# A change to a kernel

A Trainium2 kernel in raw Bass. Each change is traced through the code before it is run; then its result is given, and at the end why.

## The kernel

This version passes the check below. Parts that the changes do not touch are left out, as marked.

~~~python
from contextlib import ExitStack, contextmanager
import concourse.bass as bass
from concourse import mybir
F32 = mybir.dt.float32
F32R = mybir.dt.float32r
I32 = mybir.dt.int32
ALU = mybir.AluOpType
ACT = mybir.ActivationFunctionType
AX = mybir.AxisListType
P = 128
D = 256
DC = D // P
TOK = 128
PAIR = 2 * TOK
# ... lines 15 to 19 left out
    def sem(name):
        made.append(nc.alloc_semaphore(name=f"{tag}_{name}"))
        return made[-1]
# ... lines 23 to 25 left out
class Own:
    def __init__(self, eng, sem):
        self.eng, self.sem, self.n = eng, sem, 0
    def link(self, ins):
        ins.then_inc(self.sem, 1)
        self.n += 1
    def wait(self):
        self.eng.wait_ge(self.sem, self.n)
    def step(self, ins):
        self.link(ins)
        self.wait()
    def clear(self):
        if self.n:
            self.wait()
# ... lines 40 to 48 left out
def rsqrt_guess(own, eng, var, v_eps, half, y):
    own.step(eng.tensor_scalar(v_eps, var, EPS, None, ALU.add))
    own.link(eng.tensor_scalar(half, v_eps, -0.5, None, ALU.mult))
    own.step(eng.tensor_scalar(y.bitcast(I32), v_eps.bitcast(I32), 1, None, ALU.logical_shift_right))
def newton(own, eng, half, y, t):
    for _ in range(3):
        own.step(eng.tensor_tensor(t, y, y, ALU.mult))
        own.step(eng.tensor_tensor(t, t, half, ALU.mult))
        own.step(eng.tensor_scalar(t, t, 1.5, None, ALU.add))
        own.step(eng.tensor_tensor(y, y, t, ALU.mult))
def cross_attention(nc, ident, gate, x_src, x_dst, ctxT, wqT, wkT, wvT, woT, bias, ln2, H, tag):
    B, _, S = ctxT.shape
    HD = wqT.shape[1]
    dh = HD // H
    C = HD // P
    HC = H // C
    G = H // 4
    S2 = S + S % 2
    SCALE = float(dh) ** -0.5
    NP = x_src.shape[0] // PAIR
    PB = NP // B
    TB = 2 * PB
    RING = 4
    MANY = H > 8
    Q_ON_DVE = C > 2
    AHEAD = 3 if ln2 else 2
    QW = C * PAIR
    xs = x_src.rearrange("(n t p) d -> n p t d", t=2, p=P)
    xd = x_dst.rearrange("(n t p) d -> n p t d", t=2, p=P)
    assert PB == RING and 4 * S <= 512 and H % 8 == 0
    with semaphores(nc, tag) as sem, ExitStack() as ctx:
        def sb(name, shape, dt=F32):
            return ctx.enter_context(nc.sbuf_tensor(f"{tag}_{name}", shape, dt))
        wq_raw = sb("wq_raw", [P, DC, HD])
        wq = [sb("wq_hi", [P, DC, HD], F32R), sb("wq_lo", [P, DC, HD], F32R)]
        wo_raw = sb("wo_raw", [P, C, D])
        wo = [sb("wo_hi", [P, C, D], F32R), sb("wo_lo", [P, C, D], F32R)]
        wk = sb("wk", [P, DC, HD])
        wv = sb("wv", [P, DC, HD])
        cx = sb("cx", [P, DC, S])
        one = sb("one", [P, 1])
        head_mask = sb("head_mask", [P, HC])
        qbias = sb("qbias", [P, C])
        kbias = sb("kbias", [P, C])
        vbias = sb("vbias", [S, HD])
        obias = sb("obias", [P, D])
        ln_sb = sb("ln_sb", [P, 2, DC])
        kt = sb("kt", [P, C, S])
        kt_part = [sb("kt_hi", [P, C, S], F32R), sb("kt_lo", [P, C, S], F32R)]
        kblk = [sb("kblk_hi", [P, C, HC, S], F32R), sb("kblk_lo", [P, C, HC, S], F32R)]
        vt = sb("vt", [S, HD])
        vpad = [sb("vpad_hi", [P, H * P + P], F32R), sb("vpad_lo", [P, H * P + P], F32R)]
        x = sb("x", [P, RING, 2, D])
        res = sb("res", [P, RING, 2, D])
        stats = sb("stats", [P, 4, 6])
        mv = sb("mv", [P, 2, 2, 2])
        rs = sb("rs", [P, 2, 4, 2])
        xn = sb("xn", [P, 2, 2, D])
        xt = sb("xt", [P, DC, PAIR])
        xt_part = [sb("xt_hi", [P, DC, PAIR], F32R), sb("xt_lo", [P, DC, PAIR], F32R)]
        qt = sb("qt", [P, C, PAIR])
        q_part = [sb("q_hi", [P, 2, C, PAIR], F32R), sb("q_lo", [P, 2, C, PAIR], F32R)]
        prob = sb("prob", [P, 2, H, S2])
        half_sum = sb("half_sum", [P, 2, H, S2 // 2])
        negmax = sb("negmax", [P, H])
        rsum = sb("rsum", [P, 2, 2, H])
        rwide = sb("rwide", [P, 2, HD])
        pt = [sb("pt_hi", [P, 2, H, PAIR], F32R), sb("pt_lo", [P, 2, H, PAIR], F32R)]
        ot = sb("ot", [P, C, PAIR])
        rt = sb("rt", [P, C, PAIR])
        o_part = [sb("o_hi", [P, C, PAIR], F32R), sb("o_lo", [P, C, PAIR], F32R)]
        ps_s = ctx.enter_context(nc.psum_tensor(f"{tag}_ps_s", [P, G, 512], F32))
        ps_t = ctx.enter_context(nc.psum_tensor(f"{tag}_ps_t", [P, 2, 512], F32))
        ps_o = ctx.enter_context(nc.psum_tensor(f"{tag}_ps_o", [P, C, PAIR], F32))
        ps_m = ctx.enter_context(nc.psum_tensor(f"{tag}_ps_m", [P, 512 * max(1, C // 2)], F32))
        def diag(v):
            step = P + dh
            return [v[0:S, c * HC * P:c * HC * P + HC * step].rearrange("s (j w) -> s j w", w=step)[:, :, 0:dh]
                    for c in range(C)]
        s_w = [sem(f"w{i}") for i in range(6)]
        s_small = sem("small")
        s_ctx = sem("ctx")
# ... lines 131 to 136 stand in the diff
        ln_done = ln2_done if ln2 else ln1
        e_xt, e_q, e_s, e_t, e_pv, e_rt, e_o, e_k, e_v = (sem(n) for n in (
            "pe_xt", "pe_q", "pe_s", "pe_t", "pe_pv", "pe_rt", "pe_o", "pe_k", "pe_v"))
        xt_raw, xt_hi, xt_lo = sem("xt_raw"), sem("s_xt_hi"), sem("s_xt_lo")
        qt_raw, q_hi, q_lo = sem("qt_raw"), sem("s_q_hi"), sem("s_q_lo")
        kt_raw, kt_hi, kt_lo, kb_hi, kb_lo = (sem(n) for n in ("s_kt", "s_kt_hi", "s_kt_lo", "s_kb_hi", "s_kb_lo"))
        vt_raw, v_hi, v_lo = sem("s_vt"), sem("s_v_hi"), sem("s_v_lo")
        d_sub, a_exp, d_r = sem("sub"), sem("exp"), sem("r")
        p_sum, r_biased = sem("p_sum"), sem("r_biased")
        t_hi, t_lo = sem("t_hi"), sem("t_lo")
        r_wide, rt_copied = sem("r_wide"), sem("rt_copied")
        o_raw, o_hi, o_lo, d_fin = sem("o_raw"), sem("s_o_hi"), sem("s_o_lo"), sem("fin")
        own_v, own_a, own_p = sem("own_v"), sem("own_a"), sem("own_p")
        def batches(eng, body, own=None):
            body(0, True)
            if own:
                own.clear()
            with eng.Fori(1, B) as b:
                body(b, False)
                if own:
                    own.clear()
        def q_low(eng, n, par):
            eng.wait_ge(q_hi, n + 1)
            eng.tensor_tensor(q_part[1][:, par, :, :], qt[:, :, :], q_part[0][:, par, :, :],
                              ALU.subtract).then_inc(q_lo, 1)
        block = ctx.enter_context(nc.Block())
        @block.sync
        def _(sp):
            def load_x(n, at):
                sp.dma_start(x[:, at % RING, :, :], xs[n]).then_inc(x_in[at % RING], 16)
            def load_ctx(b):
                sp.dma_start(cx[:, :, :], ctxT[b].rearrange("(c p) s -> p c s", p=P)).then_inc(s_ctx, 16)
            load_x(0, 0)
            load_ctx(0)
            for i, (dst, src) in enumerate(((wk, wkT), (wv, wvT), (wq_raw, wqT), (wo_raw, woT))):
                sp.dma_start(dst[:, :, :], src.rearrange("(c p) n -> p c n", p=P)).then_inc(s_w[i], 16)
            small = []
            if bias:
                bq, bk, bv, bo = bias
                small += [(qbias[:, :], bq),
                          (kbias[:, :], bk),
                          (vbias[:, :], spread(bv.rearrange("(a n) -> a n", a=1), 0, S)),
                          (obias[:, :], spread(bo.rearrange("(a n) -> a n", a=1), 0, P))]
            if ln2:
                small += [(ln_sb[:, i, :], v) for i, v in enumerate(ln2)]
            for dst, src in small:
                sp.dma_start(dst, src).then_inc(s_small, 16)
            for n in range(1, AHEAD + 1):
                load_x(n, n)
            def store(n, p):
                sp.wait_ge(d_fin, n + 1)
                sp.dma_start(xd[n], res[:, p % RING, :, :]).then_inc(x_out[p % RING], 16)
            def body(b, first, last=False):
                for p in range(PB):
                    n = PB * b + p
                    if p == 1:
                        sp.wait_ge(e_v, b + 1)
                        load_ctx(0 if last else b + 1)
                    if not first:
                        sp.wait_ge(x_out[p], 16 * b)
                    sp.dma_start(res[:, p, :, :], xs[n]).then_inc(r_in[p], 16)
                    m = p + AHEAD + 1
                    if not (first and m < RING):
                        sp.wait_ge(ln1, n + AHEAD - 2)
                    load_x(m - PB if last and m >= PB else n + AHEAD + 1, m)
                    if not (first and p < 2):
                        store(n - 2, p - 2)
            body(0, True)
            with sp.Fori(1, B - 1) as b:
                body(b, False)
            body(B - 1, False, True)
            for n in (NP - 2, NP - 1):
                store(n, n)
            for i in range(RING):
                sp.wait_ge(x_out[i], 16 * B)
                sp.wait_ge(x_in[i], 16 * len(range(i, NP + AHEAD + 1, RING)))
        @block.tensor
        def _(pe):
            def k_proj(b, t):
                pe.wait_ge(s_ctx, 16 * b + 16)
                for c in range(C):
                    for k in range(DC):
                        mm = pe.matmul(ps_m[:, c * S:(c + 1) * S], wk[:, k, c * P:(c + 1) * P], cx[:, k, :],
                                       start=k == 0, stop=k == DC - 1)
                mm.then_inc(e_k, 1)
            def v_proj():
                for k in range(DC):
                    mm = pe.matmul(ps_m[0:S, 0:HD], cx[:, k, :], wv[:, k, :], start=k == 0, stop=k == DC - 1)
# ... lines 225 to 243 left out
            def scores(n, t, T):
                par = (t // 2) % 2
                cols = slice((t % 2) * TOK, (t % 2) * TOK + TOK)
                for g in range(G):
                    per = min(HC, 4)
                    for j in range(4 // per):
                        h = 4 * g + j * per
                        c = h // HC
                        for i, (a, kk) in enumerate(split_passes(q_part, kblk)):
                            mm = pe.matmul(ps_s[:, g, j * per * S:(j + 1) * per * S], a[:, par, c, cols],
# ... lines 254 to 256 left out
            def p_transpose(T, t, half):
                pe.wait_ge(a_exp, T + 1)
                for g in range(G // 2 * half, G // 2 * (half + 1)):
# ... lines 260 to 262 left out
                    for j in range(4):
                        mm = pe.transpose(ps_t[0:S, g % 2, j * TOK:(j + 1) * TOK],
                                          prob[:, t % 2, 4 * g + j, 0:S], ident[:, :])
                    mm.then_inc(e_t, 1)
            def pv(n, par, part):
                if part == 0:
                    pe.wait_ge(t_lo, G * (2 * n + 1) + G // 2)
                elif part == 2:
                    pe.wait_ge(t_lo, G * (2 * n + 2))
                for h in range(H // 4 * part, H // 4 * (part + 1)):
                    c, j = divmod(h, HC)
                    for i, (v, a) in enumerate(split_passes(vpad, pt)):
                        mm = pe.matmul(ps_o[:, c, :], v[:, h * P:(h + 1) * P], a[:, par, h, :],
                                       start=j == 0 and i == 0, stop=j == HC - 1 and i == 2)
                if part == 3:
# ... lines 278 to 377 left out
            r_transpose(n - 1)
            pv(n - 1, (n - 1) % 2, 3)
            pe.wait_ge(rt_copied, n)
            out_proj(n - 1)
        @block.scalar
        def _(act):
            own = Own(act, own_a)
            def x_parts(n):
                act.wait_ge(e_xt, n + 1)
                if not (isinstance(n, int) and n == 0):
                    act.wait_ge(xt_lo, n)
                for c in range(DC):
                    src = ps_m[:, c * PAIR:(c + 1) * PAIR]
                    if ln2:
                        ins = act.activation(xt[:, c, :], src, ACT.Identity, bias=ln_sb[:, 1, c:c + 1],
                                             scale=ln_sb[:, 0, c:c + 1])
                    else:
                        ins = act.activation(xt[:, c, :], src, ACT.Copy)
                ins.then_inc(xt_raw, 1)
                act.wait_ge(xt_raw, n + 1)
                if not (isinstance(n, int) and n == 0):
                    act.wait_ge(e_q, n)
                act.activation(xt_part[0][:, :, :], xt[:, :, :], ACT.Copy).then_inc(xt_hi, 1)
            def q_parts(n, par):
                act.wait_ge(e_q, n + 1)
                if not (isinstance(n, int) and n == 0):
                    act.wait_ge(q_lo, n)
                for c in range(C):
                    src = ps_m[:, c * PAIR:(c + 1) * PAIR]
                    if bias:
                        ins = act.activation(qt[:, c, :], src, ACT.Identity, bias=qbias[:, c:c + 1], scale=SCALE)
                    else:
                        ins = act.activation(qt[:, c, :], src, ACT.Copy, scale=SCALE)
                ins.then_inc(qt_raw, 1)
                act.wait_ge(qt_raw, n + 1)
                act.activation(q_part[0][:, par, :, :], qt[:, :, :], ACT.Copy).then_inc(q_hi, 1)
            def k_parts(b):
                act.wait_ge(e_k, b + 1)
                if not (isinstance(b, int) and b == 0):
                    act.wait_ge(kt_lo, b)
                    act.wait_ge(kb_hi, b)
                for c in range(C):
                    src = ps_m[:, c * S:(c + 1) * S]
                    if bias:
                        ins = act.activation(kt[:, c, :], src, ACT.Identity, bias=kbias[:, c:c + 1], scale=1.0)
                    else:
                        ins = act.activation(kt[:, c, :], src, ACT.Copy)
                ins.then_inc(kt_raw, 1)
                act.wait_ge(kt_raw, b + 1)
                act.activation(kt_part[0][:, :, :], kt[:, :, :], ACT.Copy).then_inc(kt_hi, 1)
            def v_parts(b, n):
                act.wait_ge(vt_raw, b + 1)
                if n is not None:
                    act.wait_ge(e_pv, n)
                for c, dst in enumerate(diag(vpad[0])):
                    ins = act.activation(dst, vt[:, c * P:(c + 1) * P].rearrange("s (j w) -> s j w", w=dh), ACT.Copy)
                ins.then_inc(v_hi, 1)
            def prob_hi(T, par, t, half):
                for g in range(G // 2 * half, G // 2 * (half + 1)):
                    act.wait_ge(e_t, G * T + g + 1)
                    dst = pt[0][0:S, par, 4 * g:4 * g + 4, t * TOK:(t + 1) * TOK]
                    act.activation(dst, ps_t[0:S, g % 2, :].rearrange("s (h q) -> s h q", h=4),
                                   ACT.Copy).then_inc(t_hi, 1)
            def exp(T, t):
                act.wait_ge(d_sub, T + 1)
                act.activation(prob[:, t, :, 0:S], prob[:, t, :, 0:S], ACT.Exp).then_inc(a_exp, 1)
            def rt_copy(n):
                act.wait_ge(e_rt, n + 1)
                if not (isinstance(n, int) and n == 0):
                    act.wait_ge(o_raw, n)
                act.activation(rt[:, :, :], ps_m[:, 0:QW].rearrange("p (c q) -> p c q", c=C),
                               ACT.Copy).then_inc(rt_copied, 1)
            def out_hi(n):
                act.wait_ge(o_raw, n + 1)
                if not (isinstance(n, int) and n == 0):
                    act.wait_ge(e_o, n)
                act.activation(o_part[0][:, :, :], ot[:, :, :], ACT.Copy).then_inc(o_hi, 1)
            if small_n := 16 * ((4 if bias else 0) + (2 if ln2 else 0)):
                act.wait_ge(s_small, small_n)
# ... lines 457 to 463 stand in the diff
                act.activation(hi[0][:, :, :], raw[:, :, :], ACT.Copy).then_inc(w_hi, 1)
            x_parts(0)
            q_parts(0, 0)
            def body(b, first):
                for p in range(PB):
                    n = PB * b + p
                    T = 2 * n
                    one_before, two_before = not first or p >= 1, not first or p >= 2
                    if one_before:
                        if not first or p >= 3:
                            act.wait_ge(e_pv, n - 2)
                        prob_hi(T - 1, (p - 1) % 2, 1, 0)
                    if two_before:
                        out_hi(n - 2)
                    x_parts(n + 1)
                    if one_before:
                        prob_hi(T - 1, (p - 1) % 2, 1, 1)
                    if p == PB - 1:
                        k_parts(b + 1)
                    exp(T, 0)
                    if two_before:
                        act.wait_ge(e_pv, n - 1)
                    prob_hi(T, p % 2, 0, 0)
                    if not MANY:
                        exp(T + 1, 1)
                    q_parts(n + 1, (p + 1) % 2)
                    prob_hi(T, p % 2, 0, 1)
                    if one_before:
                        rt_copy(n - 1)
                    if MANY:
                        exp(T + 1, 1)
# ... lines 495 to 500 stand in the diff
            out_hi(n - 2)
            prob_hi(2 * n - 1, (n - 1) % 2, 1, 1)
            rt_copy(n - 1)
            out_hi(n - 1)
        @block.gpsimd
        def _(pool):
            own = Own(pool, own_p)
            own.link(pool.memset(one[:, :], 1.0))
            own.step(pool.memset(head_mask[:, :], 1.0))
            own.step(pool.affine_select(out=head_mask[:, :], in_=head_mask[:, :], compare_op=ALU.is_ge, fill=0.0,
                                        base=0, pattern=[[-dh, HC]], channel_multiplier=1))
            pool.affine_select(out=head_mask[:, :], in_=head_mask[:, :], compare_op=ALU.is_ge, fill=0.0,
                               base=dh - 1, pattern=[[dh, HC]], channel_multiplier=-1).then_inc(s_const, 1)
            def root(n, par):
                pool.wait_ge(stat, n + 1)
                at = slice(0, 2) if ln2 else slice(par, par + 1)
                newton(own, pool, rs[:, at, 1, :], rs[:, at, 2, :], rs[:, at, 3, :])
                pool.sem_inc(root_done, 1)
            def x_low(n):
                pool.wait_ge(xt_hi, n + 1)
                pool.tensor_tensor(xt_part[1][:, :, :], xt[:, :, :], xt_part[0][:, :, :],
                                   ALU.subtract).then_inc(xt_lo, 1)
            def o_low(n):
                pool.wait_ge(o_hi, n + 1)
                if not (isinstance(n, int) and n == 0):
                    pool.wait_ge(e_o, n)
                pool.tensor_tensor(o_part[1][:, :, :], ot[:, :, :], o_part[0][:, :, :],
                                   ALU.subtract).then_inc(o_lo, 1)
            def widen(n, par, t):
                pool.wait_ge(d_r, 2 * n + t + 1)
                if not (isinstance(n, int) and n == 0):
                    pool.wait_ge(e_rt, n)
                pool.tensor_tensor(rwide[:, t, :].rearrange("p (h w) -> p h w", w=dh),
                                   spread(rsum[:, par, t, :].unsqueeze(2), 2, dh),
                                   one[:, :].unsqueeze(2).broadcast_to([P, H, dh]), ALU.mult).then_inc(r_wide, 1)
            def k_low(b):
                pool.wait_ge(kt_hi, b + 1)
                if not (isinstance(b, int) and b == 0):
                    pool.wait_ge(kb_lo, b)
                pool.tensor_tensor(kt_part[1][:, :, :], kt[:, :, :], kt_part[0][:, :, :],
                                   ALU.subtract).then_inc(kt_lo, 1)
            def k_block_low(b, T):
                pool.wait_ge(kt_lo, b + 1)
                if T is not None:
                    pool.wait_ge(e_s, T)
                for c in range(C):
                    ins = pool.tensor_tensor(kblk[1][:, c, :, :], spread(kt_part[1][:, c, :].unsqueeze(1), 1, HC),
                                             spread(head_mask[:, :].unsqueeze(2), 2, S), ALU.mult)
                ins.then_inc(kb_lo, 1)
            def fold(T, t):
                if MANY:
                    pool.wait_ge(a_exp, T + 1)
                    if not (isinstance(T, int) and T < 2):
                        pool.wait_ge(d_r, T - 1)
                    pool.tensor_tensor(half_sum[:, t, :, :], prob[:, t, :, 0:S2 // 2], prob[:, t, :, S2 // 2:S2],
                                       ALU.add).then_inc(p_sum, 1)
            def add_bias(n, at, times):
                if bias:
                    pool.wait_ge(r_in[at], 16 * times)
                    pool.tensor_tensor(res[:, at, :, :], res[:, at, :, :], spread(obias[:, :].unsqueeze(1), 1, 2),
                                       ALU.add).then_inc(r_biased, 1)
            def v_low(b):
                pool.wait_ge(v_hi, b + 1)
                for c, (hi, lo) in enumerate(zip(diag(vpad[0]), diag(vpad[1]))):
                    ins = pool.tensor_tensor(lo, vt[:, c * P:(c + 1) * P].rearrange("s (j w) -> s j w", w=dh),
# ... lines 566 to 581 stand in the diff
                    T = 2 * n
                    one_before, two_before = not first or p >= 1, not first or p >= 2
                    if two_before:
                        o_low(n - 2)
                    if one_before:
                        widen(n - 1, (p - 1) % 2, 0)
                        fold(T - 1, 1)
                    x_low(n + 1)
                    if one_before:
                        widen(n - 1, (p - 1) % 2, 1)
                    root(n + AHEAD, (p + AHEAD) % 2)
                    if p == PB - 1:
                        k_low(b + 1)
                    fold(T, 0)
                    if not Q_ON_DVE:
                        q_low(pool, n + 1, (p + 1) % 2)
                    if p == PB - 1:
                        k_block_low(b + 1, 2 * n + 2)
                    if p == 0 and not first:
                        v_low(b)
                    if one_before:
                        add_bias(n - 1, (p - 1) % RING, b + (1 if p else 0))
            if bias:
                pool.wait_ge(s_small, 16 * 4)
                own.step(pool.tensor_scalar(obias[:, :], obias[:, :], gate, None, ALU.mult))
            own.clear()
            batches(pool, body, own)
            o_low(NP - 2)
            widen(NP - 1, (NP - 1) % 2, 0)
            fold(2 * NP - 1, 1)
            widen(NP - 1, (NP - 1) % 2, 1)
            add_bias(NP - 1, RING - 1, B)
            o_low(NP - 1)
        @block.vector
        def _(dve):
            own = Own(dve, own_v)
            def ln_stats(n, par, at, times, second=True):
                dve.wait_ge(x_in[at], 16 * times)
                second = second and ln2
                sources = [(x[:, at, :, :], par)]
                if second:
                    dve.wait_ge(ln1, n)
                    sources.append((xn[:, 1 - par, :, :], 1 - par))
                if not (isinstance(n, int) and n < 2):
                    dve.wait_ge(ln_done, n - 1)
                for i, (src, _) in enumerate(sources):
                    for t in range(2):
                        own.link(dve.bn_stats(stats[:, 2 * i + t, :], src[:, t, :]))
                own.wait()
                for i, (_, q) in enumerate(sources):
                    for t in range(2):
                        own.link(dve.bn_aggr(mv[:, q, t, :], stats[:, 2 * i + t, :]))
                own.wait()
                q = slice(0, 2) if second else slice(par, par + 1)
                rsqrt_guess(own, dve, mv[:, q, :, 1], rs[:, q, 0, :], rs[:, q, 1, :], rs[:, q, 2, :])
                dve.tensor_scalar(rs[:, q, 2, :].bitcast(I32), rs[:, q, 2, :].bitcast(I32), -1, RSQRT_MAGIC,
                                  ALU.mult, ALU.add).then_inc(stat, 1)
            def layer_norm(n, par, src, done):
                for t in range(2):
                    ins = dve.tensor_scalar(xn[:, par, t, :], src[:, t, :], mv[:, par, t, 0:1],
                                            rs[:, par, 2, t:t + 1], ALU.subtract, ALU.mult)
                ins.then_inc(done, 1)
            def layer_norm_1(n, par, at):
                dve.wait_ge(root_done, n + 1)
                if not (isinstance(n, int) and n < 2):
                    dve.wait_ge(e_xt, n - 1)
                layer_norm(n, par, x[:, at, :, :], ln1)
            def layer_norm_2(n, par):
                if ln2:
                    dve.wait_ge(root_done, n + 2)
                    layer_norm(n, par, xn[:, par, :, :], ln2_done)
            def v_bias(b):
                dve.wait_ge(e_v, b + 1)
                if not (isinstance(b, int) and b == 0):
                    dve.wait_ge(v_lo, b)
                if bias:
                    dve.tensor_tensor(vt[:, :], ps_m[0:S, 0:HD], vbias[:, :], ALU.add).then_inc(vt_raw, 1)
                else:
                    dve.tensor_copy(vt[:, :], ps_m[0:S, 0:HD]).then_inc(vt_raw, 1)
            def k_block(b, T):
                dve.wait_ge(kt_hi, b + 1)
                if T is not None:
                    dve.wait_ge(e_s, T)
                for c in range(C):
                    ins = dve.tensor_tensor(kblk[0][:, c, :, :], spread(kt_part[0][:, c, :].unsqueeze(1), 1, HC),
                                            spread(head_mask[:, :].unsqueeze(2), 2, S), ALU.mult)
                ins.then_inc(kb_hi, 1)
            sc = ps_s[:, :, 0:4 * S].rearrange("p g (h s) -> p g h s", h=4)
            def shift(T, t):
                dve.wait_ge(e_s, T + 1)
                own.step(dve.tensor_reduce(negmax[:, :].rearrange("p (g h) -> p g h", h=4), sc, AX.X, ALU.max,
                                           negate=True))
                if not (isinstance(T, int) and T < 2):
                    dve.wait_ge(e_t, G * (T - 1))
                dve.tensor_tensor(prob[:, t, :, 0:S].rearrange("p (g h) s -> p g h s", h=4), sc,
                                  spread(negmax[:, :].rearrange("p (g h) -> p g h", h=4).unsqueeze(3), 3, S),
                                  ALU.add).then_inc(d_sub, 1)
            def prob_lo(T, par, t, half):
                for g in range(G // 2 * half, G // 2 * (half + 1)):
                    dve.wait_ge(t_hi, G * T + g + 1)
                    cols = slice(t * TOK, (t + 1) * TOK)
                    dve.tensor_tensor(pt[1][0:S, par, 4 * g:4 * g + 4, cols],
                                      ps_t[0:S, g % 2, :].rearrange("s (h q) -> s h q", h=4),
                                      pt[0][0:S, par, 4 * g:4 * g + 4, cols], ALU.subtract).then_inc(t_lo, 1)
            def recip_sum(T, par, t):
                if MANY:
                    dve.wait_ge(p_sum, T + 1)
                else:
                    dve.wait_ge(a_exp, T + 1)
                own.step(dve.tensor_reduce(rsum[:, par, t, :], half_sum[:, t, :, :] if MANY else prob[:, t, :, 0:S],
                                           AX.X, ALU.add))
                dve.reciprocal(rsum[:, par, t, :], rsum[:, par, t, :]).then_inc(d_r, 1)
            def normalize(n):
                dve.wait_ge(e_pv, n + 1)
                dve.wait_ge(rt_copied, n + 1)
                if not (isinstance(n, int) and n == 0):
                    dve.wait_ge(o_lo, n)
                dve.tensor_tensor(ot[:, :, :], ps_o[:, :, :], rt[:, :, :], ALU.mult).then_inc(o_raw, 1)
            def residual(n, at, times):
                dve.wait_ge(e_o, n + 1)
                if bias:
                    dve.wait_ge(r_biased, n + 1)
                else:
                    dve.wait_ge(r_in[at], 16 * times)
                src = ps_m[:, 0:2 * D].rearrange("p (t d) -> p t d", t=2)
                dve.scalar_tensor_tensor(out=res[:, at, :, :], in0=src, scalar=gate, in1=res[:, at, :, :],
                                         op0=ALU.mult, op1=ALU.add).then_inc(d_fin, 1)
            own.link(dve.memset(rs[:, :, :, :], 1.0))
            own.link(dve.memset(vpad[0][:, :].bitcast(F32), 0.0))
            own.link(dve.memset(vpad[1][:, :].bitcast(F32), 0.0))
            own.wait()
# ... lines 713 to 722 stand in the diff
            if bias:
                dve.wait_ge(s_small, 16 * 4)
            v_bias(0)
            ln_stats(1, 1, 1, 1)
            layer_norm_2(0, 0)
            for i, (part, raw) in enumerate(((wq, wq_raw), (wo, wo_raw))):
# ... lines 729 to 739 stand in the diff
                    T = 2 * n
                    m = p + AHEAD
                    one_before, two_before = not first or p >= 1, not first or p >= 2
                    layer_norm_2(n + 1, (p + 1) % 2)
                    if two_before:
                        normalize(n - 2)
                    if one_before:
                        if not first or p >= 3:
                            dve.wait_ge(e_pv, n - 2)
                        prob_lo(T - 1, (p - 1) % 2, 1, 0)
                    shift(T, 0)
                    if one_before and MANY:
                        recip_sum(T - 1, (p - 1) % 2, 1)
                    if one_before:
                        prob_lo(T - 1, (p - 1) % 2, 1, 1)
                    if not MANY:
                        recip_sum(T, p % 2, 0)
                    ln_stats(n + AHEAD, m % 2, m % RING, b + 1 + m // RING)
                    if two_before:
                        residual(n - 2, (p - 2) % RING, b + p // 2)
                        dve.wait_ge(e_pv, n - 1)
                    prob_lo(T, p % 2, 0, 0)
                    shift(T + 1, 1)
                    if MANY:
                        recip_sum(T, p % 2, 0)
                    if p == PB - 1:
                        k_block(b + 1, 2 * n + 2)
                    if Q_ON_DVE:
                        q_low(dve, n + 1, (p + 1) % 2)
                    prob_lo(T, p % 2, 0, 1)
                    layer_norm_1(n + AHEAD, m % 2, m % RING)
                    if not MANY:
                        recip_sum(T + 1, p % 2, 1)
                    if p == 0 and not first:
                        v_bias(b)
            own.clear()
            batches(dve, body, own)
            n = NP
            normalize(n - 2)
            if MANY:
                recip_sum(2 * n - 1, (n - 1) % 2, 1)
            prob_lo(2 * n - 1, (n - 1) % 2, 1, 0)
            prob_lo(2 * n - 1, (n - 1) % 2, 1, 1)
            residual(n - 2, RING - 2, B)
            normalize(n - 1)
            residual(n - 1, RING - 1, B)
WCH = 1024
class FfnWeights:
    def __init__(self, w1T, w2T, h1T, h2T, w3T):
        self.K = {"w1": w1T.shape[0] // P, "w2": w2T.shape[0] // P, "h1": h1T.shape[0] // P,
                  "h2": h2T.shape[0] // P, "w3": w3T.shape[0] // P}
        self.src = []
        self.at = {}
        col = 0
        for name, w in (("w1", w1T), ("w2", w2T), ("h1", h1T), ("h2", h2T), ("w3", w3T)):
            self.at[name] = (col, w.shape[1])
            per = WCH // w.shape[1]
            for k in range(0, self.K[name], per):
                self.src.append(w[k * P:(k + per) * P, :].rearrange("(k p) n -> p k n", p=P))
            col += self.K[name] * w.shape[1]
        self.cols = col
        assert col == WCH * len(self.src)
    def chunk(self, w, name, k, a, b):
        at, width = self.at[name]
        return w[:, at + k * width + a:at + k * width + b]
def feed_forward(nc, ident, gate, x_src, x_dst, fw, w, scales, s3, exact, tag):
    BT = 4
    BLK = BT * TOK
    NB = x_src.shape[0] // BLK
    HC = fw.K["h1"]
    XR = 2
    xs = x_src.rearrange("(n t p) d -> n p t d", t=BT, p=P)
    xd = x_dst.rearrange("(n t p) d -> n p t d", t=BT, p=P)
    ADT = F32R if exact else F32
    PARTS = 2 if exact else 1
    U = 2 * HC
    with semaphores(nc, tag) as sem, ExitStack() as ctx:
        def sb(name, shape, dt=F32):
            return ctx.enter_context(nc.sbuf_tensor(f"{tag}_{name}", shape, dt))
# ... lines 819 to 838 left out
        e_y, d_y, rooted = sem("pe_y"), sem("y_done"), sem("root")
# ... lines 840 to 842 left out
        def blocks(eng, body, own=None, end=NB // XR):
# ... lines 844 to 972 left out
        def _(pool):
            own = Own(pool, own_p)
            def root(b):
                pool.wait_ge(stat, b + 1)
                newton(own, pool, rs[:, 1, :], rs[:, 2, :], rs[:, 3, :])
                pool.sem_inc(rooted, 1)
# ... lines 979 to 983 left out
            root(0)
            x_low(0)
            def body(b, u, i, first):
                root(b + 1)
# ... lines 988 to 991 left out
        def _(dve):
            own = Own(dve, own_v)
            def ln_stats(b, at, times):
                dve.wait_ge(x_in[at], 16 * times)
                if not (isinstance(b, int) and b == 0):
                    dve.wait_ge(ln, b)
                for t in range(BT):
                    own.link(dve.bn_stats(stats[:, t, :], x[:, at, t, :]))
                own.wait()
                for t in range(BT):
                    own.link(dve.bn_aggr(mv[:, t, :], stats[:, t, :]))
                own.wait()
                rsqrt_guess(own, dve, mv[:, :, 1], rs[:, 0, :], rs[:, 1, :], rs[:, 2, :])
                dve.tensor_scalar(rs[:, 2, :].bitcast(I32), rs[:, 2, :].bitcast(I32), -1, RSQRT_MAGIC,
                                  ALU.mult, ALU.add).then_inc(stat, 1)
# ... lines 1007 to 1019 left out
            ln_stats(0, 0, 1)
            layer_norm(0, 0)
            def body(b, u_, i, first):
# ... lines 1023 to 1033 left out
                for u in range(U):
# ... lines 1035 to 1039 left out
                    if u == HC // 2:
                        ln_stats(b + 1, 1 - u_, i + 1 if u_ == 0 else i + 2)
# ... lines 1042 to 1053 left out
def self_attention(nc, ident, gate, x_src, x_dst, wq_src, wk_src, wv_src, ws_src, wo_src, bo_src, B, H, topk):
    N = x_src.shape[0] // B
    NT = N // TOK
    KC = N // P
# ... lines 1058 to 1093 left out
    with semaphores(nc, "E") as sem, ExitStack() as ctx:
# ... lines 1095 to 1115 left out
        pt = [sb("pt_hi", [P, 2, KC, PAIR], F32R), sb("pt_lo", [P, 2, KC, PAIR], F32R)]
# ... lines 1117 to 1127 left out
        before, equal = (wwide[:, :, :, :].rearrange("p n t w -> p (n t w)")[:, i * NT * H * H:(i + 1) * NT * H * H]
                         .rearrange("p (t i j) -> p t i j", i=H, j=H) for i in range(2))
        rank = sb("rank", [P, NT, H])
        one = sb("one", [P, 1])
# ... lines 1132 to 1142 left out
        stat, rooted, ln = sem("stat"), sem("root"), sem("ln")
# ... lines 1144 to 1154 left out
        def batches(eng, body, own=None, waits=True):
# ... lines 1156 to 1178 left out
        def _(sp):
# ... lines 1180 to 1196 left out
            def body(b, ahead):
# ... lines 1198 to 1212 left out
                sp.sem_inc(xb_free, 1)
            sp.sem_inc(xb_free, 1)
# ... lines 1215 to 1218 left out
        def _(pe):
# ... lines 1220 to 1316 left out
            def pv(u, half, b):
# ... lines 1318 to 1321 left out
                for i in range(KC // 2 * half, KC // 2 * (half + 1)):
                    for n, a in enumerate(pt):
# ... lines 1324 to 1404 left out
        def dve_item(dve, kind, arg, done, par, src=ps_m):
            if kind == "k":
                cols = slice(arg[-1] * 512, arg[-1] * 512 + 512)
                dve.tensor_tensor(kk[64:P, par, 0, cols], src[0:64, :], kk[0:64, par, 0, cols], ALU.subtract)
                ins = dve.tensor_tensor(kk[0:64, par, 1, cols], src[64:P, :], kk[64:P, par, 1, cols], ALU.subtract)
            elif kind == "q":
                j, n = arg[-2:]
                cols = slice(n * 512, (n + 1) * 512)
                ins = dve.scalar_tensor_tensor(out=qq[1][:, par, j, cols], in0=src[:, :], scalar=SCALE,
                                               in1=qq[0][:, par, j, cols], op0=ALU.mult, op1=ALU.subtract)
            else:
                n = arg[-1]
                ins = dve.tensor_tensor(vv[:, par, 4 * n:4 * n + 4, :, dh:P],
# ... lines 1418 to 1421 left out
        def _(act):
# ... lines 1423 to 1440 left out
            def prob_hi(v, b):
# ... lines 1442 to 1444 left out
                for g in range(2):
                    act.wait_ge(e_t, 2 * SLOTS * b + 2 * v + g + 1)
                    act.activation(pt[0][:, u % 2, 4 * g:4 * g + 4, (v % 2) * TOK:(v % 2 + 1) * TOK],
# ... lines 1448 to 1507 left out
        def _(pool):
# ... lines 1509 to 1517 left out
            def root(q, n):
                pool.wait_ge(stat, n + 1)
                newton(own, pool, rs[:, q % 2, 1, :], rs[:, q % 2, 2, :], rs[:, q % 2, 3, :])
                pool.sem_inc(rooted, 1)
# ... lines 1522 to 1539 left out
            own.link(pool.memset(one[:, :], 1.0))
# ... lines 1541 to 1543 left out
            root(0, 0)
            root(1, 1)
            split_weights(1)
            for q in range(PT_):
                convert(q, q)
                if q + 2 < PT_:
                    root(q + 2, q + 2)
            pool.wait_ge(wo_hi, 1)
            pool.tensor_tensor(wo[1][:, :, :], wo_raw, wo[0][:, :, :], ALU.subtract).then_inc(wo_lo, 1)
            def body(b):
                for v in range(SLOTS):
# ... lines 1555 to 1557 left out
                    if v in ln_at:
                        q = ln_at[v]
                        root(q, PT_ * b + PT_ + q)
# ... lines 1561 to 1570 left out
        def _(dve):
            own = Own(dve, own_v)
            def ln_stats(q, n, times):
                dve.wait_ge(xp_in[q % 2], 16 * times)
                if not (isinstance(n, int) and n < 2):
                    dve.wait_ge(ln, n - 1)
                for t in range(2):
                    own.link(dve.bn_stats(stats[:, t, :], xp[:, q % 2, t, :]))
                own.wait()
                for t in range(2):
                    own.link(dve.bn_aggr(mv[:, q % 2, t, :], stats[:, t, :]))
                own.wait()
                rsqrt_guess(own, dve, mv[:, q % 2, :, 1], rs[:, q % 2, 0, :], rs[:, q % 2, 1, :], rs[:, q % 2, 2, :])
                dve.tensor_scalar(rs[:, q % 2, 2, :].bitcast(I32), rs[:, q % 2, 2, :].bitcast(I32), -1, RSQRT_MAGIC,
                                  ALU.mult, ALU.add).then_inc(stat, 1)
# ... lines 1586 to 1597 left out
            def choose(step, b):
# ... lines 1599 to 1602 left out
                else:
                    own.wait()
# ... lines 1605 to 1608 left out
                elif step == 2:
                    ins = dve.tensor_tensor(before, other, mine, ALU.is_gt)
                elif step == 3:
                    ins = dve.tensor_tensor(equal, other, mine, ALU.is_equal)
                elif step == 4:
                    ins = dve.tensor_tensor(equal, equal, spread(lower[:, :, :].unsqueeze(1), 1, NT), ALU.mult)
                elif step == 5:
                    ins = dve.tensor_tensor(before, before, equal, ALU.add)
                elif step == 6:
                    ins = dve.tensor_reduce(rank[:, :, :], before, AX.X, ALU.add)
                else:
                    ins = dve.scalar_tensor_tensor(out=chosen[:, :, :], in0=rank[:, :, :], scalar=float(topk),
                                                   in1=score[:, :, :], op0=ALU.is_lt, op1=ALU.mult)
                if step < CHOOSE_STEPS - 1:
                    own.link(ins)
                else:
                    ins.then_inc(d_chosen, 1)
            def prob_lo(v, b):
                u = v // 2
                for g in range(2):
                    dve.wait_ge(t_hi, 2 * SLOTS * b + 2 * v + g + 1)
                    at = (slice(None), u % 2, slice(4 * g, 4 * g + 4), slice((v % 2) * TOK, (v % 2 + 1) * TOK))
                    dve.tensor_tensor(pt[1][at], ps_t[:, g, :, :], pt[0][at], ALU.subtract).then_inc(t_lo, 1)
# ... lines 1632 to 1666 left out
            for q in range(2):
                ln_stats(q, q, 1)
            for q in range(PT_):
                layer_norm(q, q, lambda: dve.wait_ge(pre_pe, q - 1) if q >= 2 else None)
                if q + 2 < PT_:
                    ln_stats(q + 2, q + 2, 2)
# ... lines 1673 to 1678 left out
            dve.sem_inc(batch_done, 1)
            dve.sem_inc(o_read, 1)
            def body(b):
                for v in range(SLOTS):
# ... lines 1683 to 1689 left out
                    if v in ln_at:
                        q = ln_at[v]
                        ln_stats(q, PT_ * b + PT_ + q, (b + 1) * (PT_ // 2) + q // 2 + 1)
# ... lines 1693 to 1711 left out
                dve.sem_inc(batch_done, 1)
# ... lines 1713 to 1715 left out
                dve.sem_inc(o_read, 1)
# ... lines 1717 to 1819 left out
def constants(nc, ident, gates, g_xattn, g_ffn):
    with semaphores(nc, "S") as sem, nc.Block() as block:
# ... lines 1822 to 1839 left out
def gated_layers(nc, t, only=None):
# ... lines 1841 to 1899 left out
~~~

## The check

Each version is built for the chip and then run in the instruction-level simulator with its race detector on. The run must end, and the outputs must be finite and agree with the reference within bounds. A version can fail by a data race, a semaphore race, a deadlock, NaN or inf, wrong values, a read of memory that it has not written, or a refusal by the build. The simulator fills memory that was never written with NaN and refuses most reads of bytes that still belong to an earlier tile.

## Change 1, to the kernel above

~~~diff
--- before.py
+++ after.py
@@ -131,6 +131,7 @@
         x_in = [sem(f"x_in{i}") for i in range(RING)]
         r_in = [sem(f"r_in{i}") for i in range(RING)]
         x_out = [sem(f"x_out{i}") for i in range(RING)]
+        s_pt_zeros = [sem("pt_hi_zeroed"), sem("pt_lo_zeroed")]
         s_const, s_zeros = sem("head_mask_made"), sem("vpad_zeroed")
         w_hi, w_lo, s_qb = sem("w_hi"), sem("w_lo"), sem("qb")
         stat, root_done, ln1, ln2_done = (sem(n) for n in ("stat", "root", "ln1", "ln2_done"))
@@ -457,7 +458,7 @@
             if bias:
                 own.step(act.activation(qbias[:, :], qbias[:, :], ACT.Copy, scale=SCALE))
             k_parts(0)
-            act.wait_ge(s_zeros, 2)
+            act.wait_ge(s_zeros, 1)
             v_parts(0, None)
             for i, (hi, raw) in enumerate(((wq, wq_raw), (wo, wo_raw))):
                 act.wait_ge(s_w[2 + i], 16)
@@ -495,6 +496,7 @@
                     if p == 0 and not first:
                         v_parts(b, n)
             own.clear()
+            act.wait_ge(s_pt_zeros[0], 1)
             batches(act, body, own)
             n = NP
             prob_hi(2 * n - 1, (n - 1) % 2, 1, 0)
@@ -566,16 +568,18 @@
                                              hi, ALU.subtract)
                 ins.then_inc(v_lo, 1)
             pool.wait_ge(s_const, 1)
+            pool.memset(pt[1][S // 32 * 32:P, :, :, :].bitcast(F32), 0.0).then_inc(s_pt_zeros[1], 1)
+            pool.wait_ge(s_pt_zeros[1], 1)
             root(0, 0)
             k_low(0)
             k_block_low(0, None)
             v_low(0)
             root(1, 1)
             x_low(0)
+            if ln2:
+                root(2, 0)
             if not Q_ON_DVE:
                 q_low(pool, 0, 0)
-            if ln2:
-                root(2, 0)
             def body(b, first):
                 for p in range(PB):
                     n = PB * b + p
@@ -713,10 +717,6 @@
             dve.sem_inc(s_zeros, 1)
             ln_stats(0, 0, 0, 1, second=False)
             own.link(dve.memset(prob[:, :, :, S:S2], 0.0))
-            for part in pt:
-                own.link(dve.memset(part[S // 32 * 32:P, :, :, :].bitcast(F32), 0.0))
-            own.wait()
-            dve.sem_inc(s_zeros, 1)
             layer_norm_1(0, 0, 0)
             dve.wait_ge(s_const, 1)
             k_block(0, None)
@@ -729,11 +729,14 @@
                 dve.wait_ge(w_hi, i + 1)
                 dve.tensor_tensor(part[1][:, :, :], raw[:, :, :], part[0][:, :, :], ALU.subtract).then_inc(w_lo, 1)
             layer_norm_1(1, 1, 1)
+            if ln2:
+                ln_stats(2, 0, 2, 1)
+            dve.memset(pt[0][S // 32 * 32:P, :, :, :].bitcast(F32), 0.0).then_inc(s_pt_zeros[0], 1)
             if Q_ON_DVE:
                 q_low(dve, 0, 0)
             if ln2:
-                ln_stats(2, 0, 2, 1)
                 layer_norm_1(2, 0, 2)
+            dve.wait_ge(s_pt_zeros[1], 1)
             def body(b, first):
                 for p in range(PB):
                     n = PB * b + p
~~~

### Trace

1. The diff, in order.
- Semaphore list: two new semaphores, `s_pt_zeros[0]` and `s_pt_zeros[1]`.
- Scalar prologue: the wait before `v_parts(0, None)` drops from `s_zeros` 2 to 1.
- Scalar, before `batches`: new wait `s_pt_zeros[0]` >= 1.
- Pool prologue: memset of `pt[1]` rows from `S // 32 * 32` to P, incrementing `s_pt_zeros[1]`, then its own wait. `root(2, 0)` moves ahead of `q_low(pool, 0, 0)`.
- Vector prologue: both `pt` memsets, an `own.wait()` and the second `s_zeros` increment go.
- Vector, later: `ln_stats(2, 0, 2, 1)` moves ahead of `q_low`, the `pt[0]` memset is added after it, and a wait on `s_pt_zeros[1]` comes before the body.

2. `s_zeros`. The vpad memsets are closed by `own.wait()`, followed by the remaining `dve.sem_inc(s_zeros, 1)`. The total is now 1 and the only printed wait is for 1, so it can be met. Is 1 enough for `v_parts(0, None)`? It writes `diag(vpad[0])` only, whose zeros completed before the increment. `v_low(0)` on Pool writes `vpad[1]` after `v_hi` >= 1, which follows Scalar's wait, so both vpad memsets precede it.

3. The removed `own.wait()` also covered the linked memset of `prob[:, :, :, S:S2]`. Who closes it now? `ln_stats(1, 1, 1, 1)` calls `own.wait()` with the cumulative `self.n`, which includes that link. The first reader of the pad column is `fold`, after `a_exp`, which follows `d_sub` from `shift(0, 0)` in the body, well past that wait. Between the two, `layer_norm_1(0, 0, 0)` reads `rs` and `mv`. Its `rs` comes through `root_done` >= 1, and `mv` was covered by the `own.wait()` inside `ln_stats(0, ...)`. Nothing depended on the lost wait.

4. `pt[0]` zero rows. First conflicting writer: `prob_hi(0, 0, 0, 0)` in Scalar's first body writes rows 0:S, which overlap the memset when S is not a multiple of 32. Scalar has waited `s_pt_zeros[0]` >= 1, and the increment is attached to the memset itself, so it fires on completion. No Scalar prologue call (`k_parts`, `v_parts`, `x_parts`, `q_parts`) writes `pt`. Order: memset, then prob_hi.

5. `pt[1]` zero rows. The first writer is `prob_lo(0, 0, 0, 0)` on Vector. `dve.wait_ge(s_pt_zeros[1], 1)` stands at the outer level, not under `if ln2`, so every layer executes it. The increment is attached to Pool's memset. The semaphore has one increment and two waits for 1, so no other increment can meet either wait.

6. Does TensorE see both sets of zeros? `pv` reads `a[:, par, h, :]` over all 128 partitions, and no printed PE line waits on `s_pt_zeros`. For n = 0, part 0 waits `t_lo` >= G + G//2; part 2 waits 2G. Each `t_lo` increment comes from a `prob_lo` that followed Vector's wait on `s_pt_zeros[1]`; that `prob_lo` also waited `t_hi`, whose producer followed Scalar's wait on `s_pt_zeros[0]`. Both chains reach PE before its first read. The memsets cover both values of `par`, all H heads and all PAIR columns, so n = 1 (par 1) reads zeros as well. Later writes touch only 0:S, so the last pair still finds them.

7. Operand legality. Pool's memset targets SBUF through an F32 bitcast, the view Vector used; Pool is barred from PSUM. The start partition is a multiple of 32. S is not printed, and the Trainium skill states no span limit by start partition. Pool's cores are not a barrier to each other, according to the Trainium skill's "GPSIMD Engine Reference", but Pool waits for its memset before `root(0, 0)` and the following Pool instructions touch other buffers.

8. Moved `ln_stats(2, 0, 2, 1)` with ln2. `x_in[2]` reaches 16 because the sync queue loads n = 1..3 up front. `ln1` >= 2 is met by `layer_norm_1(0)` and `(1)`; `ln_done` is `ln2_done` >= 1, met by `layer_norm_2(0, 0)`. It overwrites `mv` and `rs` for both parities. Their last readers were layer_norm_1(1), counted by ln1 = 2, and layer_norm_2(0), counted by ln2_done = 1. `stats` was last read by bn_aggr of n = 1, closed by `own.wait()`. No conflict with `q_low`, which uses `qt` and `q_part`.

9. Can `root(2, 0)` ahead of Pool's `q_low` close a cycle? It needs `stat` >= 3. Vector reaches that after `w_hi` 1 and 2, `v_bias(0)` and `root_done` >= 2. Scalar gives `w_hi` after `v_parts(0, None)`, needing `vt_raw` from `v_bias(0)`, which stands earlier on Vector. `root_done` = 2 comes before `root(2, 0)` on Pool. None of these waits for `q_lo`. Pool's `x_low(0)` also stands ahead of `root(2, 0)`, so PE's projection of pair 0 is fed and `q_hi` arrives later. With `Q_ON_DVE`, Vector's `q_low` waits `q_hi` >= 1, independent of `layer_norm_1(2, 0, 2)`.

10. After root: `newton` works on `rs[:, 0:2]`, with steps waited, then increments `root_done` to 3. `layer_norm_1(2, 0, 2)` waits 3 and `e_xt` >= 1 before overwriting `xn[:, 0]`, so PE has finished reading pair 0. The later `root(3, ...)` waits stat 4 from the body's first `ln_stats`. Counts keep their sequence.

11. New waits and progress. Pool's memset needs only `s_const`, made by Pool itself. Scalar's wait on `s_pt_zeros[0]` follows `q_parts(0, 0)`, so `q_hi` is already issued; Vector's memset stands behind the Vector prologue ahead of it, with `ln2` including ln_stats(2), whose inputs steps 8 and 9 cover. Neither blocks. The visible semaphore list totals about 70 of the 256 on the core, of which some are reserved. The PE lines for `q_proj` and the transposes are left out, but their semaphores and counts do not change.

12. Weighing. No race, cycle or uninitialised row emerges. The riskiest new access is PE's full-partition read of `pt[1]`, zeroed on Pool; `dve.wait_ge(s_pt_zeros[1], 1)` ahead of every `prob_lo`, with `t_lo` behind it, closes it. The remaining doubt is the unprinted S and PE code. The version is expected to pass.

Verdict before the run: it passes the check (chance of passing: 90 in 100).

### Result

The version passed the check.

## Why change 1 passed

A near version failed with a data race:

~~~text
RaceCondition: Serialization hazard (Pool instruction with Q7 core 4 writing SBUF partitions 64-79 then Pool instruction with Q7 core 0 writing SBUF partitions 64-79): the earlier instruction is Pool instruction #43 and engine Pool is only synchronized with Pool instructions through #42 when the current instruction issues; two Q7 cores both reading, or both writing, the same 16 SBUF partitions at the same time can corrupt data and hang the Pool engine (seen on trn2 hardware). Make the Pool engine wait for the earlier instruction's completion before it issues the current one.
Earlier instruction:
[cut]
~~~

From that version to this one:

~~~diff
--- before.py
+++ after.py
@@ -569,4 +569,6 @@
                 ins.then_inc(v_lo, 1)
             pool.wait_ge(s_const, 1)
+            pool.memset(pt[1][S // 32 * 32:P, :, :, :].bitcast(F32), 0.0).then_inc(s_pt_zeros[1], 1)
+            pool.wait_ge(s_pt_zeros[1], 1)
             root(0, 0)
             k_low(0)
@@ -575,8 +577,8 @@
             root(1, 1)
             x_low(0)
+            if ln2:
+                root(2, 0)
             if not Q_ON_DVE:
                 q_low(pool, 0, 0)
-            if ln2:
-                root(2, 0)
             def body(b, first):
                 for p in range(PB):
@@ -604,5 +606,4 @@
                     if one_before:
                         add_bias(n - 1, (p - 1) % RING, b + (1 if p else 0))
-            pool.memset(pt[1][S // 32 * 32:P, :, :, :].bitcast(F32), 0.0).then_inc(s_pt_zeros[1], 1)
             if bias:
                 pool.wait_ge(s_small, 16 * 4)
@@ -729,10 +730,11 @@
                 dve.tensor_tensor(part[1][:, :, :], raw[:, :, :], part[0][:, :, :], ALU.subtract).then_inc(w_lo, 1)
             layer_norm_1(1, 1, 1)
+            if ln2:
+                ln_stats(2, 0, 2, 1)
+            dve.memset(pt[0][S // 32 * 32:P, :, :, :].bitcast(F32), 0.0).then_inc(s_pt_zeros[0], 1)
             if Q_ON_DVE:
                 q_low(dve, 0, 0)
             if ln2:
-                ln_stats(2, 0, 2, 1)
                 layer_norm_1(2, 0, 2)
-            dve.memset(pt[0][S // 32 * 32:P, :, :, :].bitcast(F32), 0.0).then_inc(s_pt_zeros[0], 1)
             dve.wait_ge(s_pt_zeros[1], 1)
             def body(b, first):
~~~

The riskiest spot is Pool's new memset of `pt[1][S // 32 * 32:P, ...]`. Its operand does not start at partition 0. Q7 cores are counted from the operand's start, so its core 0 writes the partitions that core 4 handles in a Pool instruction starting at 0. That fits a start of 64, as the message's 64-79 shows.

Different buffers do not help: the message forbids two cores both writing the same 16 partitions at once. The GPSIMD page adds that consecutive Pool instructions are no barrier between cores.

Two lines keep it right. `pool.wait_ge(s_const, 1)` stands before the memset and waits for the last `affine_select`. `pool.wait_ge(s_pt_zeros[1], 1)` stands after it and before `root(0, 0)`.

The near version placed the memset after the prologue, behind Pool work from partition 0, and where `ln2` is off no wait stands directly before it. The message's order, core 4 first and then core 0, makes the memset the later instruction. The earlier one is cut; likely it is the last unwaited `q_low(pool, 0, 0)` or `x_low(0)` where `ln2` is off. That run therefore shows the need for the wait in front. The need for the wait behind follows from the same rule; its removal was not run.

On a chip. No chip run of this version is shown, and a pass in the simulator leaves that open.

The trace in hindsight. Step 7 decided it, but only partly. It found that Pool waits for its memset before `root(0, 0)`. Its added reason, "the following Pool instructions touch other buffers", is true and irrelevant, since the hazard goes by partitions. It missed the core map shifted by the operand's start, and it did not test the instruction before the memset; step 11 names `s_const` only for progress.

Recounted: the printed list gives 70 semaphores, `s_zeros` has one increment for a wait of 1, and `t_lo` for n = 0 is G + G//2, then 2G.

Step 12 left open the value of S and the unprinted PE code. The pass settles both for the simulator; the message puts the memset's start at 64.

To carry over. When a Pool instruction on operands that start above partition 0 is added among Pool instructions that start at 0, check for a completion wait on both sides of it, even where the buffers differ.
